# Perceiver block: sigmoid cross-attention, causal linear attention and a gated expert MLP

A Trainium2 kernel in raw Bass, and a series of changes to it. Each change is traced through the code, then its result is given.

The kernel normalises the queries `x`, then streams 128-row tiles of context through a four-way unrolled loop in which the tensor engine projects keys and values into `kv_ps`, turns the keys, forms scores and accumulates sigmoid attention in `o_ps`. Operands are split into a high and a low part, the vector engine making the high part of each context tile in `ctx_hi` and Pool the low part in `ctx_lo`. A causal linear attention follows, with scores in `pm`, masked tiles in `masked`, and values and weights summed in `po`. Last comes a loop over two halves of the expert layers in `LAYERS`, which streams weight chunks through `w_raw`, `w_hi` and `w_lo` and activations through four `stage` slots and `pre`. The five engines run separate instruction streams and are ordered only by counting semaphores such as `ctx_lo_made`, `lin_used`, `w_used`, `h_made` and `applied`.

## The inputs

The reference program's inputs, by name, type and shape:

~~~text
x: float32 [1, 256, 512]
ctx_1024: float32 [1, 25088, 512]
L0_xattn_Wq: float32 [512, 512]
L0_xattn_Wk: float32 [512, 512]
L0_xattn_Wv: float32 [512, 512]
L0_xattn_gq: float32 [32]
L0_xattn_bq: float32 [32]
L0_xattn_gk: float32 [32]
L0_xattn_bk: float32 [32]
L0_xattn_Wp: float32 [512, 512]
L0_xattn_bp: float32 [512]
L0_attn_qkv_w: float32 [512, 1536]
L0_attn_qkv_b: float32 [1536]
L0_attn_out_w: float32 [512, 512]
L0_attn_out_b: float32 [512]
L0_ffn_ln_g: float32 [512]
L0_ffn_ln_b: float32 [512]
L0_ffn_router_w: float32 [512, 8]
L0_ffn_up_W: float32 [8, 512, 2048]
L0_ffn_up_b: float32 [8, 2048]
L0_ffn_down_W: float32 [8, 2048, 512]
L0_ffn_down_b: float32 [8, 512]
L0_ffn_spec0_W: float32 [2, 2048, 2048]
L0_ffn_spec0_b: float32 [2, 2048]
L0_ffn_ln0_g: float32 [2, 2048]
L0_ffn_ln0_b: float32 [2, 2048]
L0_ffn_spec1a_W: float32 [2, 2048, 1024]
L0_ffn_spec1a_b: float32 [2, 1024]
L0_ffn_spec1b_W: float32 [2, 1024, 2048]
L0_ffn_spec1b_b: float32 [2, 2048]
L0_ffn_ln1_g: float32 [2, 2048]
L0_ffn_ln1_b: float32 [2, 2048]
L0_ffn_spec2_W: float32 [2, 2048, 2048]
L0_ffn_spec2_b: float32 [2, 2048]
~~~

## The kernel

This version passes the check below. Parts that the changes do not touch are left out, as marked.

~~~python
from contextlib import ExitStack
import concourse.bass as bass
from concourse import mybir
TOK, C, H, D = 256, 512, 16, 32
NK = 25088
P = 128
TT, CT = TOK // P, C // P
KT = NK // P
HG = P // D
NG = H // HG
F, E, HALVES = 2048, 8, 2
FT = F // P
UNROLL = 4
CHUNK = 2048
WR = 4
RAW = 2
LAYERS = [
    ("up0", "gelu", 4, "xn", "h1", 0, False),
    ("spec0", "norm", 16, "h1", "pre", 0, True),
    ("up1", "gelu", 4, "xn", "h1", 1, False),
    ("spec1a", "gelu", 16, "h1", "h2", 1, False),
    ("spec1b", "norm", 8, "h2", "pre", 1, True),
# ... lines 23 to 30 left out
OUT_TILES = {"up0": 16, "up1": 16, "up2": 16, "up3": 16, "spec0": 16, "spec1a": 8, "spec1b": 16,
             "spec2": 16, "down0": 0, "down1": 0, "down2": 0, "down3": 0}
NORMS = ["spec0", "spec1b"]
NORM_OUT = {"spec0": "h1", "spec1b": "h2"}
STEPS = {
    ("up1", "second"): ("mean", "spec0"), ("up1", "end"): ("squares", "spec0"),
    ("spec1a", "four"): ("variance", "spec0"), ("spec1a", "end"): ("apply", "spec0"),
    ("down0", "second"): ("mean", "spec1b"), ("down0", "end"): ("squares", "spec1b"),
    ("up2", "end"): ("variance", "spec1b"), ("spec2", "end"): ("apply", "spec1b"),
}
NORM_AFTER = {layer: norm for (layer, _), (step, norm) in STEPS.items() if step == "apply"}
def layer_chunks(name, kt):
    return (E // HALVES) if name.startswith("down") else OUT_TILES[name] * kt * P // CHUNK
ROOT_STEPS = 4
ROOT_OPS = 3 + 3 * ROOT_STEPS
CHUNKS = {n: layer_chunks(n, kt) for n, _, kt, *_ in LAYERS}
CHUNKS_HALF = sum(CHUNKS.values())
TILES_HALF = sum(OUT_TILES.values())
EARLY = {n: max(0, OUT_TILES[n] - CHUNKS[n]) for n in CHUNKS}
EARLY_HALF = sum(EARLY.values())
CHUNK_BASE, FILL_BASE, EARLY_BASE, STAGE_BASE = {}, {}, {}, {}
# ... lines 52 to 59 left out
SOURCE = {"spec0": "up0", "spec1a": "up1", "spec1b": "spec1a", "spec2": "up2",
          "down0": "spec0", "down1": "spec1b", "down2": "spec2", "down3": "up3"}
COLS, BIAS_COLS = {}, 0
# ... lines 63 to 66 left out
BIAS = {"up0": ("up_b", 0), "up1": ("up_b", 1), "up2": ("up_b", 2), "up3": ("up_b", 3),
        "spec0": ("spec0_b", 0), "spec1a": ("spec1a_b", 0), "spec1b": ("spec1b_b", 0),
        "spec2": ("spec2_b", 0)}
def perceiver_block(nc, a, out, NKT=KT):
    f32, f32r = mybir.dt.float32, mybir.dt.float32r
    ALU, ACT, AX = mybir.AluOpType, mybir.ActivationFunctionType, mybir.AxisListType.X
    nq = (NKT - 4) // UNROLL
    life = ExitStack()
    with life:
        def sb(name, shape, dt=f32, scope=life):
            return scope.enter_context(nc.sbuf_tensor(name, shape, dt))
        def ps(name, shape, scope):
            return scope.enter_context(nc.psum_tensor(name, shape, f32))
        def sem(name):
            return life.enter_context(nc.semaphore(name))
        named = {}
        def once(name):
            if name not in named:
                named[name] = sem(name)
            return named[name]
# ... lines 87 to 151 left out
        qk_max = sb("qk_max", [P, TT, 2 * C], f32, mid)
        ones = sb("ones", [P, D], f32, mid)
        qk_t = sb("qk_t", [P, 2, NG, TOK], f32, mid)
        mid_t = sb("mid_t", [P, CT, TOK], f32, mid)
        causal = sb("causal", [P, TOK + P], f32, mid)
        masked = [sb(f"masked{i}", [P, TOK + P], f32, mid) for i in range(8)]
        norm = sb("lin_norm", [P, CT, TOK], f32, mid)
        mid.close()
        early.close()
        psum_m = ExitStack()
        pm = ps("pm", [P, 4, 512], psum_m)
        po = ps("po", [P, 4, 512], psum_m)
        psum_m.close()
# ... lines 165 to 186 left out
        def as_rows(t):
            return t.rearrange("p a b -> p (a b)").rearrange("p (t c) -> p t c", t=TT)
# ... lines 189 to 213 left out
        def wait(eng, s, v):
            if not isinstance(v, int) or v > 0:
                eng.wait_ge(s, v)
        def n_of(it, r, per=1, more=0):
            if isinstance(it, int):
                return per * (4 * it + r) + more
            return it * (4 * per) + (per * r + more)
        def is_first(it, r, t):
            return isinstance(it, int) and 4 * it + r == t
        def at(half, per_half, q, per_q, more):
            v = half * per_half + more
            return v if isinstance(q, int) and q == 0 else v + q * per_q
        def one(t, i):
            return t[:, i] if isinstance(i, int) else t[:, bass.ds(i, 1)].rearrange("p o t -> p (o t)")
        def per_row(ap2, n):
            return ap2.unsqueeze(2).to_broadcast([ap2.shape[0], ap2.shape[1], n])
        def repeat(ap2, n):
            return ap2.unsqueeze(1).to_broadcast([ap2.shape[0], n, ap2.shape[1]])
        def quads(eng, name, kt):
            n = layer_chunks(name, kt) // 4
            if n <= 2:
                yield from range(n)
            else:
                with eng.Fori(0, n) as q:
                    yield q
        block = life.enter_context(nc.Block())
        @block.sync
        def _(sp):
            for name, dst in (("x", x), ("wq", wq), ("wk", wk), ("wv", wv), ("head_vecs", head_vecs)):
                sp.dma_start(dst[:], a[name]).then_inc(once(name + "_in"), 16)
            def load_ctx(it, r):
                wait(sp, ctx_lo_made, n_of(it, r, 1, -3))
                t = n_of(it, r)
                tile = a["ctx"][t] if isinstance(t, int) else \
                    a["ctx"][bass.ds(t, 1)].rearrange("o p n -> (o p) n")
                sp.dma_start(raw[r][:].rearrange("p a b -> p (a b)"), tile).then_inc(raw_in[r], 16)
            for r in range(4):
                load_ctx(0, r)
            for i in range(RAW):
                sp.dma_start(w_raw[i][:], a["w"][i]).then_inc(w_in[i], 16)
            for name, dst in (("bias_rows", rows), ("out_w", out_w), ("ln_rows", lnv),
                              ("router_w", router_w), ("down_b", down_b), ("bias_cols", vec)):
                sp.dma_start(dst[:], a[name]).then_inc(once(name + "_in"), 16)
            sp.wait_ge(once("q4_made"), NG)
            for name, dst in (("wp", wp), ("qkv_w", qkv_w)):
                sp.dma_start(dst[:], a[name]).then_inc(once(name + "_in"), 16)
            with sp.Fori(1, NKT // 4) as it:
                for r in range(4):
                    load_ctx(it, r)
            with sp.Fori(1, HALVES * CHUNKS_HALF // RAW) as it:
                for i in range(RAW):
                    sp.wait_ge(w_lo_made, it * RAW + (i - RAW + 1))
                    sp.dma_start(w_raw[i][:], a["w"][bass.ds(it * RAW + i, 1)]
                                 .rearrange("o p n -> (o p) n")).then_inc(w_in[i], 16)
            for i in range(4):
                sp.wait_ge(w_lo_made, HALVES * CHUNKS_HALF + (i - RAW + 1))
                sp.sem_inc(w_in[i % RAW], 16)
            sp.wait_ge(once("result"), 1)
            sp.dma_start(out, x[:]).then_inc(done, 16)
            sp.wait_ge(done, 16)
        @block.gpsimd
        def _(pool):
            g = nc.gpsimd
            own, count = sem("pool_own"), [0]
            def link(ins):
                count[0] += 1
                ins.then_inc(own, 1)
                pool.wait_ge(own, count[0])
            def deviations(n, tag):
                pool.wait_ge(once(tag + "_var"), 1)
                g.tensor_tensor(stat[:, 2, 0:n], stat[:, 3, 0:n], neg_half[:].to_broadcast([P, n]),
                                ALU.pow).then_inc(once(tag + "_dev"), 1)
# ... lines 286 to 294 left out
            link(g.affine_select(out=c3, in_=c3, compare_op=ALU.is_ge, fill=0.0, base=D - 1,
                                 pattern=[[D, HG], [0, D]], channel_multiplier=-1))
            g.tensor_tensor(centre[:], centre[:], ident[:], ALU.add).then_inc(once("consts"), 1)
            for i in range(2):
                link(g.memset(k_hl[i][:].bitcast(f32), 0.0))
                link(g.memset(k_hl[i][:, :, 0, D - 1:D].bitcast(f32), 1.0))
            g.memset(zeros, 0.0).then_inc(once("zeros_made"), 1)
            deviations(TT, "x")
            def low_part(it, r):
                pool.wait_ge(ctx_hi_made, n_of(it, r, 1, 1))
                wait(pool, v_made, n_of(it, r, 1, -1))
                g.tensor_tensor(ctx_lo[r % 2][:], raw[r % 4][:], ctx_hi[r % 2][:].bitcast(f32),
                                ALU.subtract).then_inc(ctx_lo_made, 1)
            def deviation(it, r):
                pool.wait_ge(k_sum_made, n_of(it, r, 1, 1))
                g.tensor_tensor(k_var[:, 1], k_var[:, 0], k_eps[:].to_broadcast([P, H]), ALU.add)\
                    .then_inc(k_var_made, 1)
                pool.wait_ge(k_var_made, n_of(it, r, 1, 1))
                wait(pool, k_normed, n_of(it, r))
                g.tensor_tensor(k_var[:, 2], k_var[:, 1], neg_half[:].to_broadcast([P, H]), ALU.pow)\
                    .then_inc(k_dev_made, 1)
            def step(it, r, last=False):
                if not last:
                    low_part(it, r + 1)
                deviation(it, r)
            low_part(0, 0)
            low_part(0, 1)
            deviations(TT * H, "q")
            deviation(0, 0)
            step(0, 1)
            with pool.Fori(0, nq) as it:
                for r in range(2, 6):
                    step(it, r)
            step(nq, 2)
            step(nq, 3, last=True)
            pool.wait_ge(once("xn_made"), TT)
            pool.wait_ge(once("bias_rows_in"), 16)
            g.tensor_tensor(x[:], x[:], repeat(rows[:, 0], TT), ALU.add).then_inc(once("x_offset"), 1)
            pool.wait_ge(once("attention_done"), 2)
            link(g.memset(causal[:], 1.0))
            for first, n in ((0, TOK), (TOK, P)):
                link(g.affine_select(out=causal[:, first:first + n], in_=causal[:, first:first + n],
                                     compare_op=ALU.is_ge, fill=0.0, base=0, pattern=[[1, n]],
                                     channel_multiplier=-1))
            g.memset(ones[:], 1.0).then_inc(once("mid_consts"), 1)
            deviations(TT, "x1")
            pool.wait_ge(once("x1n_made"), TT)
            g.tensor_tensor(x[:], x[:], repeat(rows[:, 1], TT), ALU.add).then_inc(once("x1_offset"), 1)
            pool.wait_ge(once("x2_made"), TT)
            link(g.memset(mean_w[:], 1.0 / F))
            link(g.memset(lower[:], 1.0))
# ... lines 346 to 351 left out
            def low_tiles(half, dst, base):
                def make(q):
                    for i in range(4):
                        pool.wait_ge(h_hi_made, at(half, TILES_HALF, q, 4, base + i + 1))
                        hi, lo = (one(t, q * 4 + i) for t in hid[dst])
                        g.tensor_tensor(lo, stage[i][:], hi.bitcast(f32), ALU.subtract)\
                            .then_inc(h_made, 1)
                return make
# ... lines 360 to 371 left out
        def _(act):
            s = nc.scalar
            def sigmoid(it, r, grp):
                act.wait_ge(s_made, n_of(it, r, NG, grp + 1))
                act.wait_ge(av_made, n_of(it, r, NG, grp + 1))
                s.activation(probs[grp][:], s_ps[:], ACT.Sigmoid).then_inc(probs_made, 1)
            def copy_turned(it, r, grp):
                act.wait_ge(t_made, n_of(it, r, NG, grp + 1))
                wait(act, s_made, n_of(it, r, NG, grp - 3))
                pairs = t_ps[:, grp % 2, 0:HG // 2 * P].rearrange("p (n k) -> p n k", n=HG // 2)
                s.activation(kT[grp][0:P // 2, :, 1], pairs[P // 2:P], ACT.Copy).then_inc(kt_odd_made, 1)
                s.activation(kT[grp][P // 2:P, :, 1], pairs[P // 2:P], ACT.Copy).then_inc(kt_odd_made, 1)
# ... lines 384 to 391 left out
            def step(it, r, keys=True):
                if not (is_first(it, r, 0) or is_first(it, r, 1)):
                    sigmoid(it, r - 2, 2)
                    copy_turned(it, r - 2, 3)
                    sigmoid(it, r - 2, 3)
                if not is_first(it, r, 0):
                    copy_turned(it, r - 1, 0)
                if keys:
                    square(it, r)
                if not is_first(it, r, 0):
                    sigmoid(it, r - 1, 0)
                    copy_turned(it, r - 1, 1)
                    sigmoid(it, r - 1, 1)
                    copy_turned(it, r - 1, 2)
# ... lines 406 to 415 left out
            sigmoid(nq, 3, 3)
            act.wait_ge(av_made, NG * (NKT + 1))
            s.activation(o_t[:, 2:4], o_ps[:, 2:4], ACT.Copy).then_inc(once("attention_done"), 1)
            def high(half, q, base, i):
                act.wait_ge(w_in[i % RAW], at(half, 8 * CHUNKS_HALF, q, 32, 8 * base + 16 * (i // 2 + 1)))
                act.wait_ge(w_used, at(half, CHUNKS_HALF, q, 4, base + i + 1))
                s.activation(w_hi[i][:], w_raw[i % RAW][:], ACT.Copy).then_inc(w_hi_made, 1)
            high(0, 0, 0, 0)
            high(0, 0, 0, 1)
            for i in range(TT):
                act.wait_ge(once("qk_min_made"), i + 1)
                s.activation(qk_min[:, i], qk_min[:, i], ACT.Exp).then_inc(once("qk_exp"), 1)
            high(0, 0, 0, 2)
            high(0, 0, 0, 3)
            act.wait_ge(once("logits_less_max"), 1)
            s.activation(rt[:, 1], rt[:, 0], ACT.Exp).then_inc(once("router_exp"), 1)
            act.sem_inc(f_read, 4)
            act.wait_ge(once("bias_cols_in"), 16)
            def column(key, half, q, per_q, more):
                first, per = COLS[key]
                i = at(half, per, q, per_q, first + more)
                return vec[:, i:i + 1] if isinstance(i, int) else vec[:, bass.ds(i, 1)]
            with act.Fori(0, HALVES) as half:
                for name, kind, kt, src, dst, e, last in LAYERS:
                    per = OUT_TILES[name] // layer_chunks(name, kt)
                    for q in quads(act, name, kt):
                        for i in range(4):
                            for j in range(per):
                                n = i * per + j
                                slot = n % 4
                                if j < per - 1:
                                    act.wait_ge(f_made, at(half, EARLY_HALF, q, 4 * (per - 1),
                                                           EARLY_BASE[name] + i * (per - 1) + j + 1))
                                else:
                                    act.wait_ge(w_used, at(half, CHUNKS_HALF, q, 4,
                                                           CHUNK_BASE[name] + i + 1 + 4))
                                bias = column(BIAS[name][0], half, q, 4 * per, BIAS[name][1] * FT + n)
                                if kind == "gelu":
                                    act.wait_ge(h_made, at(half, TILES_HALF, q, 4 * per,
                                                           STAGE_BASE[name] + n + 1))
                                    s.activation(stage[slot][:], f_ps[:, slot, 0:TOK], ACT.Gelu,
                                                 bias=bias).then_inc(f_read, 1)
                                else:
                                    s.activation(one(pre, q * (4 * per) + n), f_ps[:, slot, 0:TOK],
                                                 ACT.Identity, bias=bias).then_inc(f_read, 1)
                            high(half, q, CHUNK_BASE[name] + 4, i)
                    step, norm = STEPS.get((name, "end"), (None, None))
                    if step == "squares":
                        k0 = NORMS.index(norm)
                        for k in range(4):
                            act.wait_ge(centred, half * 8 + (4 * k0 + k + 1))
                            if k >= 2:
                                act.wait_ge(sq_summed, half * 8 + (4 * k0 + k - 1))
                            s.activation(sq[k % 2][:], pre[:, 4 * k:4 * k + 4], ACT.Square)\
                                .then_inc(sq_made, 1)
                    if step == "apply":
                        k0 = NORMS.index(norm)
                        with act.Fori(0, 4) as q:
                            act.wait_ge(scaled, at(half, 8, q, 1, 4 * k0 + 1))
                            for i in range(4):
                                act.wait_ge(h_made, at(half, TILES_HALF, q, 4, STAGE_BASE[norm] + i + 1))
                                s.activation(stage[i][:], one(pre, q * 4 + i),
                                             ACT.Gelu if k0 == 0 else ACT.Identity,
                                             bias=column(f"ln{k0}_b", half, q, 4, i),
                                             scale=column(f"ln{k0}_g", half, q, 4, i))\
                                    .then_inc(applied, 1)
        @block.vector
        def _(dve):
            v = nc.vector
            own, count = sem("dve_own"), [0]
            def link(ins):
                count[0] += 1
                ins.then_inc(own, 1)
                dve.wait_ge(own, count[0])
                return ins
            def low(half, q, base, i):
                dve.wait_ge(w_hi_made, at(half, CHUNKS_HALF, q, 4, base + i + 1))
                v.tensor_tensor(w_lo[i][:], w_raw[i % RAW][:], w_hi[i][:].bitcast(f32), ALU.subtract)\
                    .then_inc(w_lo_made, 1)
            def row_stats(src, tag):
# ... lines 496 to 500 left out
                dve.wait_ge(once(tag + "_dev"), 1)
            def layernorm_rows(dst, src, tag):
                row_stats(src, tag)
                for i in range(TT):
                    v.tensor_scalar(dst[:, i], src[:, i], row_mean[:, i, 0:1], stat[:, 2, i:i + 1],
                                    ALU.subtract, ALU.mult).then_inc(once(tag + "n_made"), 1)
            def layernorm(dst, src, cen, sqr, eps, tag, meanwhile):
                n, w = dst.shape[1], dst.shape[2]
                link(v.tensor_reduce(stat[:, 1, 0:n], src, AX, ALU.add))
                link(v.tensor_scalar(stat[:, 0, 0:n], stat[:, 1, 0:n], 1.0 / w, None, ALU.mult))
                link(v.tensor_tensor(cen, src, per_row(stat[:, 0, 0:n], w), ALU.subtract))
                dve.sem_inc(once(tag + "_read"), 1)
                link(v.tensor_tensor(sqr, cen, cen, ALU.mult))
                link(v.tensor_reduce(stat[:, 1, 0:n], sqr, AX, ALU.add))
                v.tensor_scalar(stat[:, 3, 0:n], stat[:, 1, 0:n], 1.0 / w, eps, ALU.mult, ALU.add)\
                    .then_inc(once(tag + "_var"), 1)
                meanwhile()
                dve.wait_ge(once(tag + "_dev"), 1)
                link(v.tensor_tensor(dst, cen, per_row(stat[:, 2, 0:n], w), ALU.mult))
            def high_part(it, r):
                if isinstance(it, int):
                    dve.wait_ge(raw_in[r % 4], 16 * (it + r // 4 + 1))
                else:
                    dve.wait_ge(raw_in[r % 4], it * 16 + 16 * (r // 4 + 1))
                wait(dve, v_made, n_of(it, r, 1, -1))
                v.tensor_copy(ctx_hi[r % 2][:], raw[r % 4][:]).then_inc(ctx_hi_made, 1)
            def copy_turned(it, r, grp):
                dve.wait_ge(t_made, n_of(it, r, NG, grp + 1))
                wait(dve, s_made, n_of(it, r, NG, grp - 3))
                pairs = t_ps[:, grp % 2, 0:HG // 2 * P].rearrange("p (n k) -> p n k", n=HG // 2)
                v.tensor_copy(kT[grp][0:P // 2, :, 0], pairs[0:P // 2]).then_inc(kt_even_made, 1)
                v.tensor_copy(kT[grp][P // 2:P, :, 0], pairs[0:P // 2]).then_inc(kt_even_made, 1)
            def copy_values(it, r):
                dve.wait_ge(v_made, n_of(it, r, 1, 1))
                wait(dve, av_made, n_of(it, r, NG))
                v.tensor_copy(v_sb[r % 2][:], kv_ps[:, 1]).then_inc(v_copied, 1)
            def sum_squares(it, r):
                dve.wait_ge(k_sq_made, n_of(it, r, 1, 1))
                v.tensor_reduce(k_var[:, 0], k_sq[:], AX, ALU.add).then_inc(k_sum_made, 1)
            def normalise(it, r):
                dve.wait_ge(k_kept, n_of(it, r, 1, 1))
                dve.wait_ge(k_dev_made, n_of(it, r, 1, 1))
                v.tensor_tensor(k_n[:], k_c[:, :, 0:D - 1], per_row(k_var[:, 2], D - 1), ALU.mult)\
                    .then_inc(k_normed, 1)
            def split_keys(it, r):
                dve.wait_ge(k_normed, n_of(it, r, 1, 1))
                hi, lo = (k_hl[r % 2][:, :, i, 0:D - 1] for i in range(2))
                wait(dve, t_made, n_of(it, r, NG, -NG))
                v.tensor_copy(hi, k_n[:]).then_inc(k_hi_made, 1)
                dve.wait_ge(k_hi_made, n_of(it, r, 1, 1))
                v.tensor_tensor(lo, k_n[:], hi.bitcast(f32), ALU.subtract).then_inc(k_split, 1)
            def step(it, r, keys=True, more=True):
                if not is_first(it, r, 0):
                    normalise(it, r - 1)
                    split_keys(it, r - 1)
                if not (is_first(it, r, 0) or is_first(it, r, 1)):
                    copy_turned(it, r - 2, 3)
                if not is_first(it, r, 0):
                    copy_values(it, r - 1)
                if more:
                    high_part(it, r + 1)
                if not is_first(it, r, 0):
                    copy_turned(it, r - 1, 0)
                if keys:
                    sum_squares(it, r)
                if not is_first(it, r, 0):
                    copy_turned(it, r - 1, 1)
                    copy_turned(it, r - 1, 2)
            dve.wait_ge(once("consts"), 1)
            link(v.tensor_copy(ident_r[:], ident[:]))
            dve.wait_ge(once("x_in"), 16)
            layernorm_rows(xn, x, "x")
            dve.wait_ge(once("wv_in"), 16)
            link(v.tensor_copy(wv_hi[:], wv[:]))
            v.tensor_tensor(wv_lo[:], wv[:], wv_hi[:].bitcast(f32), ALU.subtract)\
                .then_inc(once("wv_split"), 1)
            dve.wait_ge(once("xn_turned"), TT)
            v.tensor_copy(x_t[:], s_ps[:]).then_inc(once("x_t_made"), 1)
            dve.wait_ge(once("wk_centred"), 1)
            for c in range(CT):
                wk_ps = (t_ps[:, c % 2] if c < 2 else
                         o_ps[:, 2 * (c % 2):2 * (c % 2) + 2].rearrange("p g t -> p (g t)"))
                link(v.tensor_copy(wk_hi[:, c], wk_ps))
                link(v.tensor_tensor(wk_lo[:, c], wk_ps, wk_hi[:, c].bitcast(f32), ALU.subtract))
            dve.sem_inc(once("wk_split"), 1)
            high_part(0, 0)
            high_part(0, 1)
            dve.wait_ge(once("q_made"), 1)
            heads = [b[:].rearrange("p t (h d) -> p (t h) d", h=H) for b in big]
            qn, tmp = heads
            layernorm(qn, kv_ps[:].rearrange("p t (h d) -> p (t h) d", h=H), qn, tmp, 1e-5, "q",
                      lambda: sum_squares(0, 0))
            dve.wait_ge(once("head_vecs_in"), 16)
            gq, bq, gk, bk = (repeat(head_vecs[:, i], TT * H) for i in range(4))
            link(v.tensor_tensor(qn, qn, gq, ALU.mult))
            link(v.tensor_tensor(qn, qn, bq, ALU.add))
            link(v.tensor_scalar(big[0][:], big[0][:], float(D) ** -0.5, None, ALU.mult))
            link(v.tensor_tensor(tmp, qn, bk, ALU.mult))
            link(v.tensor_reduce(stat[:, 0, 0:TT * H], tmp, AX, ALU.add))
            link(v.tensor_tensor(qn, qn, gk, ALU.mult))
            link(v.tensor_tensor(tmp[:, :, 0:D - 1], qn[:, :, 0:D - 1],
                                 qn[:, :, D - 1:D].to_broadcast([P, TT * H, D - 1]), ALU.subtract))
            link(v.tensor_copy(tmp[:, :, D - 1], stat[:, 0, 0:TT * H]))
            parts = q_parts[:].rearrange("p t h a d -> p (t h) a d")
            link(v.tensor_copy(parts[:, :, 0].bitcast(f32r), tmp))
            link(v.tensor_tensor(parts[:, :, 2], tmp, parts[:, :, 0], ALU.subtract))
            link(v.tensor_copy(parts[:, :, 1], parts[:, :, 0]))
            v.tensor_copy(parts[:, :, 3], parts[:, :, 2]).then_inc(once("q_split"), 1)
            for grp in range(NG):
                dve.wait_ge(once("q_turned"), grp + 1)
                v.tensor_copy(q4[:, HG * grp:HG * grp + HG], q_turned_in[grp % 2]).then_inc(once("q4_made"), 1)
            step(0, 1)
            with dve.Fori(0, nq) as it:
                for r in range(2, 6):
                    step(it, r)
            step(nq, 2)
            step(nq, 3, more=False)
            step(nq, 4, keys=False, more=False)
            copy_turned(nq, 3, 3)
            dve.wait_ge(av_made, NG * (NKT + 1))
            v.tensor_copy(o_t[:, 0:2], o_ps[:, 0:2]).then_inc(once("attention_done"), 1)
            dve.wait_ge(once("x_offset"), 1)
            for i in range(TT):
                dve.wait_ge(once("cross_made"), i + 1)
                link(v.tensor_tensor(x[:, i], x[:, i], pm[:, i], ALU.add))
            layernorm_rows(xn, x, "x1")
            for i in range(TT):
                dve.wait_ge(once("x1n_turned"), i + 1)
                v.tensor_copy(mid_t[:, :, i * P:(i + 1) * P],
                              po[:, i].rearrange("p (c t) -> p c t", c=CT)).then_inc(once("x1_t_made"), 1)
            low(0, 0, 0, 0)
            low(0, 0, 0, 1)
# ... lines 633 to 649 left out
            dve.wait_ge(once("mid_consts"), 1)
            for h in range(H):
                dve.wait_ge(once("lin_scores"), h + 1)
                wait(dve, once("lin_used"), h // HG - 1)
                v.tensor_tensor(masked[h % 8][:], pm[:, h % 4, 0:TOK + P], causal[:], ALU.mult)\
                    .then_inc(once("lin_masked"), 1)
            for grp in range(NG):
                dve.wait_ge(once("lin_used"), grp + 1)
                values, weights = po[:, grp, 0:TOK], po[:, grp, TOK:2 * TOK]
                link(v.tensor_scalar(norm[:, grp], weights, 1e-6, None, ALU.add))
                link(v.reciprocal(norm[:, grp], norm[:, grp]))
                v.tensor_tensor(mid_t[:, grp], values, norm[:, grp], ALU.mult)\
                    .then_inc(once("lin_t_made"), 1)
            low(0, 0, 0, 2)
            low(0, 0, 0, 3)
            dve.wait_ge(once("x1_offset"), 1)
            for i in range(TT):
                dve.wait_ge(once("self_made"), i + 1)
                v.tensor_tensor(x[:, i], x[:, i], pm[:, 2 + i], ALU.add).then_inc(once("x2_made"), 1)
            dve.wait_ge(once("x2_made"), TT)
            layernorm_rows(xn, x, "x2")
# ... lines 671 to 673 left out
            for i in range(TT):
                link(v.scalar_tensor_tensor(nx[:, i], xn[:, i], row_mean[:, i, 0:1], lnv[:, 0],
                                            ALU.subtract, ALU.mult))
                v.scalar_tensor_tensor(nx[:, i], nx[:, i], stat[:, 2, i:i + 1], lnv[:, 1],
                                       ALU.mult, ALU.add).then_inc(once("nx_made"), 1)
            for i in range(TT):
                dve.wait_ge(once("nx_turned"), i + 1)
                v.tensor_copy(nx_t[:, :, i * P:(i + 1) * P],
                              f_ps[:, i].rearrange("p (c t) -> p c t", c=CT)).then_inc(once("nx_t_made"), 1)
            dve.wait_ge(once("nx_t_made"), TT)
            link(v.tensor_copy(hid["xn"][0][:], nx_t))
# ... lines 685 to 722 left out
            def high_tile(half, q, per_q, name, dst, e, last, n):
                if name in NORMS:
                    dve.wait_ge(applied, at(half, 2 * FT, q, per_q, FT * e + n + 1))
                else:
                    dve.wait_ge(f_read, at(half, TILES_HALF, q, per_q, FILL_BASE[name] + n + 1 + 4))
                tile, high = stage[n % 4][:], one(hid[dst][0], q * per_q + n)
                if last:
                    factor = one(gate, half * (E // 2) + e)
                    v.tensor_tensor(high, tile, factor, ALU.mult)
                    v.tensor_tensor(tile, tile, factor, ALU.mult).then_inc(h_hi_made, 1)
                else:
                    v.tensor_copy(high, tile).then_inc(h_hi_made, 1)
            def free(half, dst, name):
                order = [l[0] for l in LAYERS]
                k = order.index(name)
                readers = [l[0] for l in LAYERS if l[3] == dst]
                before = [n for n in readers if order.index(n) <= k]
                if before:
                    end = CHUNK_BASE[before[-1]] + CHUNKS[before[-1]]
                else:
                    end = CHUNK_BASE[readers[-1]] + CHUNKS[readers[-1]]
                    dve.wait_ge(w_used, half * end + 4)
                    return
                dve.wait_ge(w_used, half * CHUNKS_HALF + (4 + end))
            def normalisation(half, what):
# ... lines 748 to 765 left out
                if step == "variance":
                    done_before = [ROOT_OPS * k0]
                    def follow(ins):
                        done_before[0] += 1
                        ins.then_inc(root_step, 1)
                        dve.wait_ge(root_step, half * (2 * ROOT_OPS) + done_before[0])
# ... lines 772 to 782 left out
                    for k in range(4):
                        part = pre[:, 4 * k:4 * k + 4]
                        v.tensor_tensor(part, part, repeat(root, 4), ALU.mult).then_inc(scaled, 1)
                if step == "apply":
                    after = next(layer for layer, n in NORM_AFTER.items() if n == norm)
# ... lines 788 to 791 left out
            with dve.Fori(0, HALVES) as half:
                for name, kind, kt, src, dst, e, last in LAYERS:
                    per = OUT_TILES[name] // layer_chunks(name, kt)
                    for q in quads(dve, name, kt):
                        if kind == "gelu":
                            free(half, dst, name)
                        for i in range(4):
                            if kind == "gelu":
                                for j in range(per):
                                    high_tile(half, q, 4 * per, name, dst, e, last, i * per + j)
                            low(half, q, CHUNK_BASE[name] + 4, i)
                            if i == 1:
                                normalisation(half, STEPS.get((name, "second")))
                        if isinstance(q, int) and q == 0:
                            normalisation(half, STEPS.get((name, "four")))
                    if kind == "norm":
                        dve.wait_ge(f_read, half * TILES_HALF + (FILL_BASE[name] + FT + 4))
                        v.tensor_reduce(sums[:, 0], pre[:].rearrange("p f t -> p t f"), AX, ALU.add)\
                            .then_inc(pre_summed, 1)
                    normalisation(half, STEPS.get((name, "end")))
            link(v.tensor_tensor(x[:], x[:], xn[:], ALU.add))
            dve.wait_ge(w_used, 4 + HALVES * CHUNKS_HALF)
            v.tensor_tensor(x[:], x[:], y_ps[:], ALU.add).then_inc(once("result"), 1)
        @block.tensor
        def _(pe):
            t = nc.tensor
            def turn_rows(dst, src_rows, made, turned):
                for i in range(TT):
# ... lines 820 to 822 left out
                    ins.then_inc(once(turned), 1)
            pe.wait_ge(once("consts"), 1)
            pe.wait_ge(once("wk_in"), 16)
            for c in range(CT):
# ... lines 827 to 846 left out
            def projection(it, r, first, last):
                for m in range(first, last):
                    if m == 0:
                        pe.wait_ge(ctx_lo_made, n_of(it, r, 1, 1))
                        wait(pe, k_kept, n_of(it, r))
                    if m == 12:
                        wait(pe, v_copied, n_of(it, r))
                    project(it, r, m // 12, m % 12 // 3, m % 3)
# ... lines 855 to 873 left out
            def attend(it, r, grp):
                pe.wait_ge(probs_made, n_of(it, r, NG, grp + 1))
                pe.wait_ge(v_copied, n_of(it, r, 1, 1))
                for h in range(HG):
                    ins = t.matmul(o_ps[D * h:D * h + D, grp], v_sb[r % 2][:, P * grp + D * h:P * grp + D * h + D],
                                   probs[grp][:, h], start=False, stop=False, skip_group_check=True)
                ins.then_inc(av_made, 1)
            QUARTER, BEFORE = 6, 4
            def step(it, r, project_it=True):
                for q in range(4):
                    a0, a1 = QUARTER * q, QUARTER * (q + 1)
                    half_way = a0 + BEFORE
                    if project_it:
                        projection(it, r, a0, half_way)
                    if not too_early(it, r, q - 2):
                        scores(it, *group(r, q - 2))
                    if project_it:
                        projection(it, r, half_way, a1)
                    if not too_early(it, r, q - 1):
                        turn_keys(it, *group(r, q - 1))
                    if not too_early(it, r, q - 3):
                        attend(it, *group(r, q - 3))
            def group(r, q):
                return r - 1 + q // 4, q % 4
            def too_early(it, r, q):
                return isinstance(it, int) and 4 * it + r - 1 + q // 4 < 0
            pe.wait_ge(once("zeros_made"), 1)
            pe.wait_ge(once("wk_split"), 1)
            for i in range(2):
                ins = t.matmul(o_ps[:, 2 * i:2 * i + 2].rearrange("p g t -> p (g t)"), zeros[:, 0:P],
                               zeros, start=True, stop=True)
            ins.then_inc(av_made, NG)
            pe.wait_ge(once("wv_split"), 1)
            pe.wait_ge(once("q_read"), 1)
            projection(0, 0, 0, 24)
            pe.wait_ge(once("q_split"), 1)
            for grp in range(NG):
                wait(pe, once("q4_made"), grp - 1)
                for h in range(HG):
                    for i in range(TT):
                        ins = t.transpose(q_turned_in[grp % 2][:, h, i * P:(i + 1) * P],
                                          q_parts[:, i, HG * grp + h].rearrange("p a d -> p (a d)"),
                                          ident[:])
                ins.then_inc(once("q_turned"), 1)
            pe.wait_ge(once("q4_made"), NG)
            pe.sem_inc(w_used, 2)
            step(0, 1)
            with pe.Fori(0, nq) as it:
                for r in range(2, 6):
                    step(it, r)
            step(nq, 2)
            step(nq, 3)
# ... lines 926 to 957 left out
            def lin_scores(h):
                grp, first = h // HG, D * (h % HG)
                q, k = (qk_t[first:first + D, i, grp] for i in range(2))
                pe.wait_ge(once("qk_t_made"), 2 * TT)
                wait(pe, once("lin_masked"), h - 3)
                t.matmul(pm[:, h % 4, 0:TOK], k[:, 0:P], q, start=True, stop=True)
                t.matmul(pm[:, h % 4, TOK:TOK + P], k[:, P:TOK], q[:, P:TOK], start=True, stop=True)\
                    .then_inc(once("lin_scores"), 1)
            def lin_values(grp):
                pe.wait_ge(once("lin_masked"), HG * (grp + 1))
                for j in range(2):
                    for i in range(TT):
                        for h in range(HG):
                            head = HG * grp + h
                            left = ones[:] if j else qkv[:, i, 2 * C + D * head:2 * C + D * (head + 1)]
                            ins = t.matmul(po[D * h:D * h + D, grp, j * TOK + i * P:(j + 1) * TOK],
                                           left, masked[head % 8][:, i * TOK:TOK + i * P],
                                           start=(i == 0), stop=(i == TT - 1), skip_group_check=True)
                ins.then_inc(once("lin_used"), 1)
            pe.wait_ge(once("mid_consts"), 1)
            for h in range(HG):
                lin_scores(h)
            for grp in range(NG):
                if grp + 1 < NG:
                    for h in range(HG):
                        lin_scores(HG * (grp + 1) + h)
                lin_values(grp)
            pe.wait_ge(once("lin_t_made"), NG)
            pe.wait_ge(once("out_w_in"), 16)
            for i in range(TT):
                for c in range(CT):
                    ins = t.matmul(pm[:, 2 + i], mid_t[:, c, i * P:(i + 1) * P], out_w[:, c],
                                   start=(c == 0), stop=(c == CT - 1))
                ins.then_inc(once("self_made"), 1)
# ... lines 992 to 997 left out
                                   router_w[:, c], start=(c == 0), stop=(c == CT - 1))
            ins.then_inc(once("logits"), 1)
            pe.wait_ge(once("gates"), 1)
            for i in range(TT):
                ins = t.transpose(m_ps[0:E, 1, i * P:(i + 1) * P], rt[:, 5, i], ident[:])
            ins.then_inc(once("gates_turned"), 1)
            pe.wait_ge(once("gate_split"), 1)
            for e in range(E):
                for part in range(2):
                    ins = t.matmul(f_ps[:, e // 2, (e % 2) * TOK:(e % 2 + 1) * TOK],
                                   pick[:, e:e + 1].to_broadcast([E, P]), gate_parts[:, part],
                                   start=(part == 0), stop=(part == 1))
                if e % 4 == 3:
                    ins.then_inc(once("gates_spread"), 1)
            pe.wait_ge(once("gate_t_made"), 1)
            pe.wait_ge(once("down_b_in"), 16)
            for i in range(TT):
                t.matmul(y_ps[:, i], gate_t[:, i * P:(i + 1) * P], down_b[:], start=True, stop=True)
            pe.wait_ge(once("gates_copied"), 2)
            def moments(half, what):
                step, norm = what or (None, None)
                k0 = NORMS.index(norm) if norm else 0
                if step == "mean":
                    pe.wait_ge(pre_summed, half * 2 + (k0 + 1))
                    t.matmul(m_ps[:, 0, 0:TOK], mean_w[:], sums[:, 0], start=True, stop=True)\
                        .then_inc(mean_made, 1)
                if step == "variance":
                    for k in range(4):
                        pe.wait_ge(sq_summed, half * 8 + (4 * k0 + k + 1))
                        ins = t.matmul(m_ps[:, 1, 0:TOK], mean_w[:], sums[:, 1 + k], start=(k == 0),
                                       stop=(k == 3))
# ... lines 1029 to 1035 left out
                    def source(k):
                        if src != "xn":
                            made = STAGE_BASE[SOURCE[name]] + k + 1 + 4
                            pe.wait_ge(h_made, half * TILES_HALF + made)
# ... lines 1040 to 1072 left out
def kernel(**inputs):
# ... lines 1074 to 1079 left out
    def chunks(w):
        return w.reshape(-1, P, w.shape[1]).transpose(1, 0, 2)
# ... lines 1082 to 1087 left out
    def columns(v):
        return v.reshape(-1, P).T
# ... lines 1090 to 1122 left out
    given = {k: nc.dram_tensor(k + "_dram", v.shape, mybir.dt.from_np(v.dtype), kind="ExternalInput").ap()
             for k, v in arrays.items()}
    out = nc.dram_tensor("out_dram", (P, TT, C), mybir.dt.float32, kind="ExternalOutput").ap()
# ... lines 1126 to 1129 left out
~~~

## The check

Each version is built for the chip and then run in the instruction-level simulator with its race detector on. The run must end, and the outputs must be finite and agree with the reference within bounds. A version can fail by a data race (a PSUM bank conflict among them), a semaphore race, a deadlock, NaN or inf, wrong values, a read of memory that it has not written, or a refusal by the build. The simulator fills memory that was never written with NaN and refuses most reads of bytes that still belong to an earlier tile.

## Change 1, to the kernel above

~~~diff
--- before.py
+++ after.py
@@ -300,6 +300,10 @@
                 link(g.memset(k_hl[i][:, :, 0, D - 1:D].bitcast(f32), 1.0))
             g.memset(zeros, 0.0).then_inc(once("zeros_made"), 1)
             deviations(TT, "x")
+            deviations(TT * H, "q")
+            pool.wait_ge(once("xn_made"), TT)
+            pool.wait_ge(once("bias_rows_in"), 16)
+            g.tensor_tensor(x[:], x[:], repeat(rows[:, 0], TT), ALU.add).then_inc(once("x_offset"), 1)
             def low_part(it, r):
                 pool.wait_ge(ctx_hi_made, n_of(it, r, 1, 1))
                 wait(pool, v_made, n_of(it, r, 1, -1))
@@ -318,18 +322,13 @@
                     low_part(it, r + 1)
                 deviation(it, r)
             low_part(0, 0)
-            low_part(0, 1)
-            deviations(TT * H, "q")
-            deviation(0, 0)
+            step(0, 0)
             step(0, 1)
             with pool.Fori(0, nq) as it:
                 for r in range(2, 6):
                     step(it, r)
             step(nq, 2)
             step(nq, 3, last=True)
-            pool.wait_ge(once("xn_made"), TT)
-            pool.wait_ge(once("bias_rows_in"), 16)
-            g.tensor_tensor(x[:], x[:], repeat(rows[:, 0], TT), ALU.add).then_inc(once("x_offset"), 1)
             pool.wait_ge(once("attention_done"), 2)
             link(g.memset(causal[:], 1.0))
             for first, n in ((0, TOK), (TOK, P)):
~~~

The Pool engine's `deviations(TT * H, "q")` and the addition of `rows[:, 0]` into `x` move ahead of the first `low_part`, and `step(0, 0)` replaces the separate calls. Two things are to be checked: whether every earlier reader of `x` has finished once `xn_made` reaches `TT`, and whether `q_var` can be raised before Pool has incremented `ctx_lo_made` at all.

`layernorm_rows(xn, x, "x")` calls `row_stats` and then, for `i` = 0 and 1, issues the `tensor_scalar` that reads `x[:, i]` and increments `xn_made`. All are vector instructions on a strict FIFO queue, so the second increment stands behind every read. Pool writes `x` only after `pool.wait_ge(once("xn_made"), TT)`, a count of 2, and the vector engine's later additions into `x` wait for `x_offset`.

`layernorm` raises `q_var` before it calls `meanwhile()`. Ahead of it stand `high_part(0, 0)` and `high_part(0, 1)`, whose `v_made` counts of -1 and 0 emit no wait. The tensor engine waits for `q_read`, which follows `q_made`, before `projection(0, 0, 0, 24)` first asks for `ctx_lo_made`. Of the vector engine's work up to its `q_dev` wait, only `sum_squares(0, 0)` needs that projection, and it comes after `q_var`.

Pool's new early wait, `bias_rows_in`, is met too: sync queues that load before `sp.wait_ge(once("q4_made"), NG)`, and the first four `load_ctx` counts, -3 to 0, emit no wait. Then `low_part(0, 0)` and `step(0, 0)` issue the same three pieces of work in the same order, so every count is reached.

Verdict: it passes the check.

Result: the version passed the check.

## Change 2, to the kernel above

~~~diff
--- before.py
+++ after.py
@@ -965,12 +965,13 @@
                     .then_inc(once("lin_scores"), 1)
             def lin_values(grp):
                 pe.wait_ge(once("lin_masked"), HG * (grp + 1))
-                for j in range(2):
-                    for i in range(TT):
+                first = (grp % 2) * TOK
+                for i in range(TT):
+                    for j in range(2):
                         for h in range(HG):
                             head = HG * grp + h
                             left = ones[:] if j else qkv[:, i, 2 * C + D * head:2 * C + D * (head + 1)]
-                            ins = t.matmul(po[D * h:D * h + D, grp, j * TOK + i * P:(j + 1) * TOK],
+                            ins = t.matmul(po[D * h:D * h + D, 2 * j + grp // 2, first + i * P:first + TOK],
                                            left, masked[head % 8][:, i * TOK:TOK + i * P],
                                            start=(i == 0), stop=(i == TT - 1), skip_group_check=True)
                 ins.then_inc(once("lin_used"), 1)
~~~

In `lin_values` the matmuls put values and weights into separate banks of `po`, two groups to a bank, and the loop over `i` becomes the outer one. Two things are to be checked: whether each `start=True` leaves intact every sum still open in its bank, and whether the vector engine's `values` and `weights` slices name the `po` columns that `lin_values` writes for that `grp`.

With `D` = 32, each `h` writes its own quadrant. A group writes bank `grp // 2` of `po` for `j` = 0 and bank `2 + grp // 2` for `j` = 1, with one `start=True` in each bank and quadrant. Group 1 starts in the banks of group 0 only after both `i` steps of group 0 were issued, and matmuls complete in program order. A start clears bits and no data, so no open sum is touched.

The vector engine still reads `po[:, grp, 0:TOK]` and `po[:, grp, TOK:2 * TOK]`. Its mask loop waits for `lin_used` up to `15 // HG - 1` = 2, so groups 0 and 1 are finished when `lin_masked` reaches 16. That count also releases `lin_values(3)`. At `grp` = 1 the vector engine asks for `lin_used` 2 and reads `po[:, 1, 256:512]`, in the bank where groups 2 and 3 now put their values. Nothing orders that read against those writes, and the Trainium skill's PSUM page calls two engines on one bank and quadrant a collision.

At `grp` = 0 the divisor is already group 1's values, a fault that only the final comparison would show.

Verdict: it fails with a data race.

Result: the version failed with a data race.

~~~text
PsumBankConflict: PSUM bank conflict (core 0): DVE READ(po) and the earlier PE WRITE(po) both use PSUM bank 5, partitions 0-31, and nothing orders them: the earlier instruction is PE instruction #12755 and engine DVE is only synchronized with PE instructions through #12730. Two engines may not access one 2048-byte PSUM bank within the same 32-partition quadrant at the same time, reads included and whether or not their bytes overlap (here partitions 0-31 on PE and 0-127 on DVE): the bank is one single-ported RAM per partition and the hardware does not arbitrate. On trn2 the NEFF runs to completion and NRT reports TRAINIUM_NC_ERROR_TYPE_PSUM_COLLISION (NRT_EXEC_COMPLETED_WITH_ERR, code 1004), a colliding read can return corrupted data and a colliding Activation or DVE write is mostly dropped; measured for every pairing of a PE write, an Activation read or write and a DVE read or write in one block, clean across quadrants and across banks. Order the two with a semaphore wait, or put them on different banks. (neuron-cc's scheduler fences such pairs, in a pass concourse does not run; Tile serializes the accesses to each PSUM bank.)
[cut]
~~~

## Change 3, to the kernel above

~~~diff
--- before.py
+++ after.py
@@ -655,7 +655,8 @@
                     .then_inc(once("lin_masked"), 1)
             for grp in range(NG):
                 dve.wait_ge(once("lin_used"), grp + 1)
-                values, weights = po[:, grp, 0:TOK], po[:, grp, TOK:2 * TOK]
+                values, weights = (po[:, 2 * j + grp // 2, (grp % 2) * TOK:(grp % 2 + 1) * TOK]
+                                   for j in range(2))
                 link(v.tensor_scalar(norm[:, grp], weights, 1e-6, None, ALU.add))
                 link(v.reciprocal(norm[:, grp], norm[:, grp]))
                 v.tensor_tensor(mid_t[:, grp], values, norm[:, grp], ALU.mult)\
@@ -965,8 +966,9 @@
                     .then_inc(once("lin_scores"), 1)
             def lin_values(grp):
                 pe.wait_ge(once("lin_masked"), HG * (grp + 1))
-                for j in range(2):
-                    for i in range(TT):
+                first = (grp % 2) * TOK
+                for i in range(TT):
+                    for j in range(2):
                         for h in range(HG):
                             head = HG * grp + h
                             left = ones[:] if j else qkv[:, i, 2 * C + D * head:2 * C + D * (head + 1)]
~~~

The vector engine takes `values` and `weights` from new slices of `po`, and `lin_values` defines `first` and runs its `i` loop outside its `j` loop. Two things are to be checked: whether the matmul's destination in `po` is the region those slices read for each `grp`, and whether no `start=True` clears `has_written` bits that a still open accumulation in that bank needs.

The matmul still writes `po[D * h:D * h + D, grp, j * TOK + i * P:(j + 1) * TOK]`, and `first` is used nowhere. The new `weights` slice at `grp` = 0 has `j` = 1 and names `po[:, 2, 0:256]`, in the bank that `lin_values(2)` fills. Before head 12 the mask loop waits for `lin_used` at `12 // HG - 1` = 2, which covers groups 0 and 1 only. `lin_values(2)` is released by `lin_masked` 12, so it runs while the vector engine masks heads 12 to 15 and moves on to the division.

There the wait at `grp` = 0 is `lin_used` 1, already met. The vector read of bank 2 of `po` and the tensor engine's writes to it share all four quadrants, with no semaphore between them: a data race on `po`.

The loop order holds a second fault. Both `j` share bank `grp`, so the `start=True` of `i` = 0, `j` = 1 clears the bits of `j` = 0, and `i` = 1 then overwrites columns 128 to 255. That raises no error and would show only in the outputs, so the race is met first.

Verdict: it fails with a data race.

Result: the version failed with a data race.

~~~text
PsumBankConflict: PSUM bank conflict (core 0): DVE READ(po) and the earlier PE WRITE(po) both use PSUM bank 6, partitions 0-31, and nothing orders them: the earlier instruction is PE instruction #12743 and engine DVE is only synchronized with PE instructions through #12730. Two engines may not access one 2048-byte PSUM bank within the same 32-partition quadrant at the same time, reads included and whether or not their bytes overlap (here partitions 0-31 on PE and 0-127 on DVE): the bank is one single-ported RAM per partition and the hardware does not arbitrate. On trn2 the NEFF runs to completion and NRT reports TRAINIUM_NC_ERROR_TYPE_PSUM_COLLISION (NRT_EXEC_COMPLETED_WITH_ERR, code 1004), a colliding read can return corrupted data and a colliding Activation or DVE write is mostly dropped; measured for every pairing of a PE write, an Activation read or write and a DVE read or write in one block, clean across quadrants and across banks. Order the two with a semaphore wait, or put them on different banks. (neuron-cc's scheduler fences such pairs, in a pass concourse does not run; Tile serializes the accesses to each PSUM bank.)
[cut]
~~~

## Change 4, to the kernel above

~~~diff
--- before.py
+++ after.py
@@ -34,7 +34,7 @@
 NORM_OUT = {"spec0": "h1", "spec1b": "h2"}
 STEPS = {
     ("up1", "second"): ("mean", "spec0"), ("up1", "end"): ("squares", "spec0"),
-    ("spec1a", "four"): ("variance", "spec0"), ("spec1a", "end"): ("apply", "spec0"),
+    ("spec1a", "four"): ("variance", "spec0"), ("spec1b", "spread"): ("apply", "spec0"),
     ("down0", "second"): ("mean", "spec1b"), ("down0", "end"): ("squares", "spec1b"),
     ("up2", "end"): ("variance", "spec1b"), ("spec2", "end"): ("apply", "spec1b"),
 }
@@ -155,7 +155,7 @@
         mid_t = sb("mid_t", [P, CT, TOK], f32, mid)
         causal = sb("causal", [P, TOK + P], f32, mid)
         masked = [sb(f"masked{i}", [P, TOK + P], f32, mid) for i in range(8)]
-        norm = sb("lin_norm", [P, CT, TOK], f32, mid)
+        lin_norm = sb("lin_norm", [P, CT, TOK], f32, mid)
         mid.close()
         early.close()
         psum_m = ExitStack()
@@ -236,6 +236,11 @@
             else:
                 with eng.Fori(0, n) as q:
                     yield q
+        def spread_tiles(name, q, i):
+            if (name, "spread") not in STEPS:
+                return ()
+            per = FT // CHUNKS[name]
+            return range(per * (4 * q + i), per * (4 * q + i + 1))
         block = life.enter_context(nc.Block())
         @block.sync
         def _(sp):
@@ -435,11 +440,21 @@
                 first, per = COLS[key]
                 i = at(half, per, q, per_q, first + more)
                 return vec[:, i:i + 1] if isinstance(i, int) else vec[:, bass.ds(i, 1)]
+            def apply(half, q, norm, n):
+                k0 = NORMS.index(norm)
+                act.wait_ge(scaled, at(half, 8, q, 1, 4 * k0 + n // 4 + 1))
+                act.wait_ge(h_made, at(half, TILES_HALF, q, 4, STAGE_BASE[norm] + n + 1))
+                s.activation(stage[n % 4][:], one(pre, q * 4 + n),
+                             ACT.Gelu if k0 == 0 else ACT.Identity,
+                             bias=column(f"ln{k0}_b", half, q, 4, n),
+                             scale=column(f"ln{k0}_g", half, q, 4, n)).then_inc(applied, 1)
             with act.Fori(0, HALVES) as half:
                 for name, kind, kt, src, dst, e, last in LAYERS:
                     per = OUT_TILES[name] // layer_chunks(name, kt)
                     for q in quads(act, name, kt):
                         for i in range(4):
+                            for n in spread_tiles(name, q, i):
+                                apply(half, 0, STEPS[name, "spread"][1], n)
                             for j in range(per):
                                 n = i * per + j
                                 slot = n % 4
@@ -456,6 +471,8 @@
                                     s.activation(stage[slot][:], f_ps[:, slot, 0:TOK], ACT.Gelu,
                                                  bias=bias).then_inc(f_read, 1)
                                 else:
+                                    if (name, "spread") in STEPS:
+                                        act.wait_ge(applied, half * (2 * FT) + (q * (4 * per) + n + 1))
                                     s.activation(one(pre, q * (4 * per) + n), f_ps[:, slot, 0:TOK],
                                                  ACT.Identity, bias=bias).then_inc(f_read, 1)
                             high(half, q, CHUNK_BASE[name] + 4, i)
@@ -469,16 +486,9 @@
                             s.activation(sq[k % 2][:], pre[:, 4 * k:4 * k + 4], ACT.Square)\
                                 .then_inc(sq_made, 1)
                     if step == "apply":
-                        k0 = NORMS.index(norm)
                         with act.Fori(0, 4) as q:
-                            act.wait_ge(scaled, at(half, 8, q, 1, 4 * k0 + 1))
                             for i in range(4):
-                                act.wait_ge(h_made, at(half, TILES_HALF, q, 4, STAGE_BASE[norm] + i + 1))
-                                s.activation(stage[i][:], one(pre, q * 4 + i),
-                                             ACT.Gelu if k0 == 0 else ACT.Identity,
-                                             bias=column(f"ln{k0}_b", half, q, 4, i),
-                                             scale=column(f"ln{k0}_g", half, q, 4, i))\
-                                    .then_inc(applied, 1)
+                                apply(half, q, norm, i)
         @block.vector
         def _(dve):
             v = nc.vector
@@ -656,9 +666,9 @@
             for grp in range(NG):
                 dve.wait_ge(once("lin_used"), grp + 1)
                 values, weights = po[:, grp, 0:TOK], po[:, grp, TOK:2 * TOK]
-                link(v.tensor_scalar(norm[:, grp], weights, 1e-6, None, ALU.add))
-                link(v.reciprocal(norm[:, grp], norm[:, grp]))
-                v.tensor_tensor(mid_t[:, grp], values, norm[:, grp], ALU.mult)\
+                link(v.tensor_scalar(lin_norm[:, grp], weights, 1e-6, None, ALU.add))
+                link(v.reciprocal(lin_norm[:, grp], lin_norm[:, grp]))
+                v.tensor_tensor(mid_t[:, grp], values, lin_norm[:, grp], ALU.mult)\
                     .then_inc(once("lin_t_made"), 1)
             low(0, 0, 0, 2)
             low(0, 0, 0, 3)
@@ -800,6 +810,11 @@
                                 for j in range(per):
                                     high_tile(half, q, 4 * per, name, dst, e, last, i * per + j)
                             low(half, q, CHUNK_BASE[name] + 4, i)
+                            for n in spread_tiles(name, q, i):
+                                norm = STEPS[name, "spread"][1]
+                                if n == 0:
+                                    free(half, NORM_OUT[norm], name)
+                                high_tile(half, 0, 4, norm, NORM_OUT[norm], NORMS.index(norm), True, n)
                             if i == 1:
                                 normalisation(half, STEPS.get((name, "second")))
                         if isinstance(q, int) and q == 0:
~~~

The apply step of `spec0` moves from the end of `spec1a` into the chunks of `spec1b`, and the buffer `norm` is renamed `lin_norm`. Two things are to be checked: whether the waits on `applied`, `h_made` and `w_hi_made` among the engines can all be met in the new order, and whether each `pre` tile is read by `apply` before `spec1b` overwrites it.

`spec1b` has 8 chunks, so `spread_tiles` gives chunk c the tiles 2c and 2c + 1. The scalar engine applies them, writes two `pre` tiles and ends the chunk with `high`; the vector engine's `low` waits for that `w_hi_made`, and then `high_tile` waits for `applied`. `apply` waits for `h_made` at `STAGE_BASE[norm] + n + 1`, while `source` places tile k at `+ k + 1 + 4`. Tile n thus needs tile n - 4, which belongs to chunk c - 2 or, for the first four, was staged before. Chunk c - 2 needs only its own `high` and `apply` calls, already issued. `free` asks for `w_used` through `spec1a`, one chunk less than the `high` of chunk 0 asked for. No wait points forward.

With `per` = 2, `spec1b` writes tile `q * (4 * per) + n` = 2c + j in the chunk that applied it. Its wait on `applied` asks for `half` * 32 + 2c + j + 1, the increment of that very `apply`, which stands earlier in the same queue. The vector engine's scaling is ordered by `scaled` at `n // 4 + 1`.

The rename is consistent: all uses of the buffer become `lin_norm`, leaving `norm` free as a local.

Verdict: it passes the check.

Result: the version passed the check.

## Change 5, to the kernel above

~~~diff
--- before.py
+++ after.py
@@ -965,8 +965,8 @@
                     .then_inc(once("lin_scores"), 1)
             def lin_values(grp):
                 pe.wait_ge(once("lin_masked"), HG * (grp + 1))
-                for j in range(2):
-                    for i in range(TT):
+                for i in range(TT):
+                    for j in range(2):
                         for h in range(HG):
                             head = HG * grp + h
                             left = ones[:] if j else qkv[:, i, 2 * C + D * head:2 * C + D * (head + 1)]
~~~

In `lin_values` the loop over `i` becomes the outer one and the loop over `j` the inner one, with the destinations in `po` unchanged. Two things are to be checked: whether the increment of `lin_used` still follows every matmul of the group, and whether the `i = 1` matmul of each `j` still finds set the `has_written` bits that its `i = 0` matmul left.

`ins.then_inc(once("lin_used"), 1)` attaches to the last matmul issued, now `i` = 1, `j` = 1, `h` = 3. Matmuls complete in program order, so the increment still follows all 16 of the group, and the vector engine reads a finished bank.

The destination for both `j` lies in one 2 KiB bank, `po[..., grp, ...]`: values in columns 0 to 255, weights in 256 to 511. Each `h` has its own quadrant. The order per quadrant is now values `i` = 0 with `start=True`, weights `i` = 0 with `start=True`, values `i` = 1, weights `i` = 1. The Trainium skill's PSUM page states that such a start clears the `has_written` bits of the whole bank in the quadrants written, whichever columns it writes.

So the weights' start clears the bits that the values' first matmul set. Values `i` = 1, with `start=False`, then finds columns 128 to 255 clear and overwrites them. For queries 128 to 255 the contribution of keys 0 to 127 is lost from the numerator, while the weights keep both parts. No error is raised, and `mid_t` carries wrong quotients into the output.

Verdict: it gives wrong values.

Result: the version gave wrong values.

~~~text
output 0 (1, 256, 512): relative error 2.189e-02 (under 2e-2 is asked for); farthest at (0, 224, 40): -339.24188232421875 for -658.7459716796875
~~~
